# A change to a kernel

A Trainium2 kernel in Tile for eight cores. Each change is traced through the code before it is run; then its result is given, and at the end why.

## The inputs

From the reference program:

~~~python
kernel_name = 'mk_recurrent_d1_jaxref_r4_187eda'
~~~

The reference program's inputs, by name, type and shape, before any split over the cores:

~~~text
L0_attn_x: bfloat16 [2, 2048, 512]
L0_attn_norm_w: bfloat16 [512]
L0_attn_norm_b: bfloat16 [512]
L0_attn_x_proj_w: bfloat16 [256, 512]
L0_attn_dt_proj_w: bfloat16 [512, 128]
L0_attn_dt_proj_b: bfloat16 [512]
L0_attn_A_log: bfloat16 [512, 64]
L0_attn_D_param: bfloat16 [512]
L0_attn_out_proj_w: bfloat16 [512, 512]
L0_ffn_wa: bfloat16 [512, 16]
L0_ffn_rg: bfloat16 [16, 512, 256]
L0_ffn_rgb: bfloat16 [16, 256]
L0_ffn_rw1: bfloat16 [16, 512, 256]
L0_ffn_rb1: bfloat16 [16, 256]
L0_ffn_rw2: bfloat16 [16, 256, 512]
L0_ffn_rb2: bfloat16 [16, 512]
L0_ffn_sg: bfloat16 [2, 512, 256]
L0_ffn_sgb: bfloat16 [2, 256]
L0_ffn_sw1: bfloat16 [2, 512, 256]
L0_ffn_sb1: bfloat16 [2, 256]
L0_ffn_sw2: bfloat16 [2, 256, 512]
L0_ffn_sb2: bfloat16 [2, 512]
~~~

## The kernel

This version passes the check below.

~~~python
import itertools
from concourse import mybir
import concourse.bass as bass
from concourse.masks import make_identity
from concourse.kernels.custom_comms.mesh import tile_mesh_allgather_device, tile_mesh_alltoall_device
F32 = mybir.dt.float32
BF = mybir.dt.bfloat16
AF = mybir.ActivationFunctionType
ALU = mybir.AluOpType
RG = [list(range(8))]
EPS = 1e-5
NT = 16
NR = 4
ND = 5
E_R, E_S = 16, 2
def input_shard_spec():
    own = ("core_b", "hbm")
    return {
        "L0_attn_dt_proj_w": (own, None),
        "L0_attn_dt_proj_b": (own,),
        "L0_attn_A_log": (own, None),
    }
def kernel(tc, ins, outs):
    nc = tc.nc
    V, A, G, T, S = nc.vector, nc.scalar, nc.gpsimd, nc.tensor, nc.sync
    out = outs[0]
    g = {k[3:]: v[tuple(slice(None) for _ in v.shape)] for k, v in ins.items()}
    x = g["attn_x"]
    xf = x.flatten_outer_dims()
    pid = nc.partition_id()
    qoff = (pid % 4) * 128
    brow = (pid // 4) * 2048
    with tc.sbuf_pool(name="const", bufs=1) as cp, \
         tc.sbuf_pool(name="work", bufs=2) as wp, \
         tc.tile_pool(name="dram", bufs=1, space=bass.MemoryType.DRAM) as dp, \
         tc.psum_pool(name="psA", bufs=3) as psA, \
         tc.psum_pool(name="psV", bufs=3) as psV, \
         tc.psum_pool(name="psM", bufs=2) as psM:
        def mtile(shape, dtype=F32):
            return psM.tile(shape, dtype, tag="m", name="m")
        xin = {}
        def front_load(i0, n):
            W = n * 128
            xt = wp.tile([128, 2, 512], BF, name="xt")
            xo = wp.tile([128, 2, 128], BF, name="xo")
            rows = xf[bass.ds(brow + i0 * 128, W), :]
            rowso = xf[bass.ds(brow + i0 * 128, W), bass.ds(qoff, 128)]
            for o in range(2):
                S.dma_start(out=xt[64 * o:64 * o + 64, 0:n, :],
                            in_=rows.rearrange("(n t o) d -> o t n d", t=64, o=2)[o])
            for o in range(2):
                S.dma_start(out=xo[64 * o:64 * o + 64, 0:n, :],
                            in_=rowso.rearrange("(n t o) d -> o t n d", t=64, o=2)[o])
            return xt, xo
        xpw = wp.tile([128, 2, 512], BF, name="xpw", tag="big", bufs=1)
        S.dma_start(out=xpw[:], in_=g["attn_x_proj_w"].rearrange("(a p) d -> p a d", p=128))
        xin[0] = front_load(0, 2)
        A.preload_act_table_set("natural_log_exp_and_others")
        ident = cp.tile([128, 128], BF, name="ident")
        make_identity(nc, ident[:])
        ones = cp.tile([1, 128], BF, name="ones")
        V.memset(ones[:], 1.0)
        al = wp.tile([128, 64], BF, name="al", bufs=1)
        for s_ in range(4):
            S.dma_start(out=al[32 * s_:32 * s_ + 32, :], in_=g["attn_A_log"].rearrange("(h s c) n -> s h c n", h=2, s=4)[s_])
        ae = wp.tile([128, 64], BF, name="ae", bufs=1)
        A.activation(ae[:], al[:], AF.Exp)
        hm = wp.tile([128, 2, 2], F32, name="hm", bufs=1)
        for gh in range(2):
            V.tensor_reduce(hm[:, gh, :], ident[:].rearrange("p (G g h c) -> p g h G c", G=2, g=2, h=2)[:, gh], axis=mybir.AxisListType.XY, op=ALU.add)
        Ast = cp.tile([128, 2, 128], BF, name="Ast")
        for gh in range(2):
            for h in range(2):
                V.tensor_scalar(Ast[:, gh, 64 * h:64 * h + 64], ae[:], hm[:, gh, h:h + 1], -1.0, op0=ALU.mult, op1=ALU.mult)
        selq = cp.tile([64, 2, 128], BF, name="selq")
        G.memset(selq[:], 0.0)
        for h in range(2):
            V.tensor_copy(selq[:, h, h:h + 127:2], ident[0:64, 0:64])
        onec = cp.tile([64, 1], BF, name="onec")
        V.memset(onec[:], 1.0)
        nw = cp.tile([128, 4], BF, name="nw")
        nb = cp.tile([128, 4], BF, name="nb")
        dpar = cp.tile([128, 4], BF, name="dpar")
        for t_, k_ in ((nw, "attn_norm_w"), (nb, "attn_norm_b"), (dpar, "attn_D_param")):
            S.dma_start(out=t_[:], in_=g[k_].rearrange("(k p) -> p k", p=128))
        nwf = cp.tile([128, 4], F32, name="nwf")
        V.tensor_copy(nwf[:], nw[:])
        dparf = cp.tile([128, 4], F32, name="dparf")
        V.tensor_copy(dparf[:], dpar[:])
        wown = cp.tile([128, 128], BF, name="wown")
        bown = cp.tile([128, 128], BF, name="bown")
        wob = wp.tile([128, 2, 128], BF, name="wob", bufs=1)
        dtb = cp.tile([1, 128], BF, name="dtb")
        S.dma_start(out=wob[:, 0, :], in_=g["attn_norm_w"][bass.ds(qoff, 128)].partition_broadcast(128))
        S.dma_start(out=wob[:, 1, :], in_=g["attn_norm_b"][bass.ds(qoff, 128)].partition_broadcast(128))
        def perm(t2):
            return t2.rearrange("p (h s c) -> p s h c", h=2, s=4)
        for t_, k_ in ((wown, 0), (bown, 1)):
            V.tensor_copy(t_[:].rearrange("p (s h c) -> p s h c", s=4, h=2), perm(wob[:, k_, :]))
        S.dma_start(out=dtb[:], in_=g["attn_dt_proj_b"].unsqueeze(0))
        wdr = cp.tile([128, 4, 128], BF, name="wdr")
        wB = cp.tile([128, 4, 64], BF, name="wB")
        wCd = cp.tile([128, 4, 2, 64], BF, name="wCd")
        wBd = cp.tile([128, 4, 2, 64], BF, name="wBd")
        wraw = wp.tile([128, 4, 256], BF, name="wraw", tag="xsT", bufs=1)
        for k in range(4):
            ps = mtile([128, 256], BF)
            for a_ in range(2):
                T.transpose(ps[:, a_ * 128:(a_ + 1) * 128], xpw[:, a_, k * 128:(k + 1) * 128], ident[:])
            V.tensor_copy(wraw[:, k, :], ps[:])
            V.tensor_scalar(wdr[:, k, :], wraw[:, k, 0:128], nwf[:, k:k + 1], None, op0=ALU.mult)
            V.tensor_scalar(wB[:, k, :], wraw[:, k, 128:192], nwf[:, k:k + 1], None, op0=ALU.mult)
            for h in range(2):
                V.tensor_copy(wBd[:, k, h, :], wB[:, k, :])
                V.tensor_scalar(wCd[:, k, h, :], wraw[:, k, 192:256], nwf[:, k:k + 1], None, op0=ALU.mult)
        psb = mtile([128, 512])
        for k in range(4):
            T.matmul(psb[:, 0:1], wraw[:, k, 0:128], nb[:, k:k + 1], start=(k == 0), stop=(k == 3))
        bdr = cp.tile([128, 1], F32, name="bdr")
        V.tensor_copy(bdr[:], psb[:, 0:1])
        bBn = cp.tile([128, 1], F32, name="bBn")
        bCn = cp.tile([128, 1], F32, name="bCn")
        bBbc = cp.tile([1, 64], BF, name="bBbc")
        for j, (dst, lo) in enumerate(((bBn, 128), (bCn, 192))):
            psb = mtile([128, 512])
            for h in range(2):
                for k in range(4):
                    T.matmul(psb[64 * h:64 * h + 64, 0:1], wraw[:, k, lo:lo + 64], nb[:, k:k + 1], start=(k == 0), stop=(k == 3))
            V.tensor_copy(dst[:], psb[:, 0:1])
        psb = mtile([128, 512])
        for k in range(4):
            T.matmul(psb[0:1, 0:64], nb[:, k:k + 1], wraw[:, k, 128:192], start=(k == 0), stop=(k == 3))
        V.tensor_copy(bBbc[:], psb[0:1, 0:64])
        dtw = wp.tile([128, 128], BF, name="dtw", bufs=1)
        S.dma_start(out=dtw[:], in_=g["attn_dt_proj_w"])
        dtwT = cp.tile([128, 128], BF, name="dtwT")
        ps = mtile([128, 128], BF)
        T.transpose(ps[:], dtw[:], ident[:])
        V.tensor_copy(dtwT[:].rearrange("p (s h c) -> p s h c", s=4, h=2), perm(ps[:]))
        dtbp = cp.tile([1, 128], BF, name="dtbp")
        V.tensor_copy(dtbp[:].rearrange("p (s h c) -> p s h c", s=4, h=2), perm(dtb[:]))
        bdD = [dp.tile([2, 64 * 4160], BF, name=f"bdD{i}") for i in range(ND)]
        XD = [dp.tile([2, 8, 17408], BF, name=f"XD{i}") for i in range(ND)]
        bcD = [dp.tile([128, 64], BF, name=f"bcD{i}") for i in range(8)]
        zt = wp.tile([128, 512], BF, name="zt", bufs=1)
        G.memset(zt[:], 0.0)
        def zero_fill(i):
            for e in range(2):
                S.dma_start(out=XD[i][e, :, 0:16384].rearrange("g (p f) -> p g f", p=32),
                            in_=zt[0:32].unsqueeze(1).to_broadcast([32, 8, 512]))
            for h in range(2):
                S.dma_start(out=bdD[i][h, 0:64 * 4096].rearrange("(p a f) -> p a f", p=64, a=8),
                            in_=zt[0:64].unsqueeze(1).to_broadcast([64, 8, 512]))
        NB = 8
        Cw = [[cp.tile([128, 64, 32], BF, name=f"Cw{i}_{o}") for o in range(2)] for i in range(1)]
        B2s = cp.tile([128, NB, 128], BF, name="B2s")
        for i in range(1):
            for o in range(2):
                G.memset(Cw[i][o][:], 0.0)
        G.memset(B2s[:], 0.0)
        Hb = [cp.tile([128, 2 + 4096], BF, name=f"H{i}") for i in range(2)]
        p1 = cp.tile([128, 4096], BF, name="p1")
        for i in range(2):
            G.memset(Hb[i][:, 0:2], 0.0)
        carry0 = cp.tile([128, 2, 16], BF, name="carry0")
        V.memset(carry0[:], 0.0)
        def rstd(var, n, both, nm):
            v1 = wp.tile([128, n], F32, name=nm + "v1")
            V.tensor_scalar(v1[:], var, EPS, None, op0=ALU.add)
            if both:
                rv = wp.tile([128, n], F32, name=nm + "rv")
                V.reciprocal(rv[:], v1[:])
                V.tensor_tensor(rv[:], rv[:], var, op=ALU.mult)
                V.scalar_tensor_tensor(v1[:], rv[:], EPS, v1[:], op0=ALU.add, op1=ALU.mult)
            ln = wp.tile([128, n], F32, name=nm + "ln")
            A.activation(ln[:], v1[:], AF.Ln)
            r = wp.tile([128, n], F32, name=nm + "r")
            A.activation(r[:], ln[:], AF.Exp, scale=-0.5)
            return r
        fr = {}
        def front(i0, n):
            xt, xo = xin.pop(i0) if i0 in xin else front_load(i0, n)
            W = n * 128
            st = wp.tile([128, 4, 6], F32, name="st")
            mv = wp.tile([128, 4, 2], F32, name="mv")
            for j in range(n):
                V.bn_stats(st[:, j, :], xt[:, j, :])
                V.bn_aggr(mv[:, j, :], st[:, j, :])
            yield
            r = rstd(mv[:, 0:n, 1], n, True, "f")
            yield
            xs = xt
            xso = wp.tile([128, 2, 128], BF, name="xso")
            for j in range(n):
                V.tensor_scalar(xs[:, j, :], xt[:, j, :], mv[:, j, 0:1], r[:, j:j + 1], op0=ALU.subtract, op1=ALU.mult)
                V.tensor_scalar(xso[:, j, :].rearrange("p (s h c) -> p s h c", s=4, h=2), perm(xo[:, j, :]), mv[:, j, 0:1], r[:, j:j + 1], op0=ALU.subtract, op1=ALU.mult)
                yield
            G.tensor_tensor(xso[:, 0:n, :], xso[:, 0:n, :], wown[:].unsqueeze(1).to_broadcast([128, n, 128]), op=ALU.mult)
            G.tensor_tensor(xso[:, 0:n, :], xso[:, 0:n, :], bown[:].unsqueeze(1).to_broadcast([128, n, 128]), op=ALU.add)
            xsT = wp.tile([128, 4, 256], BF, name="xsT", bufs=1)
            ps = mtile([128, 4, 256], BF)
            for j in range(n):
                for k in range(4):
                    T.transpose(ps[:, k, j * 128:(j + 1) * 128], xs[:, j, k * 128:(k + 1) * 128], ident[:])
            A.activation(xsT[:, :, 0:W], ps[:, :, 0:W], AF.Copy)
            if i0 >= 2 and i0 + n < NT:
                xin[i0 + n] = front_load(i0 + n, 2)
            yield
            ps = mtile([128, 2, 256])
            Bn = wp.tile([128, 2, 64], BF, name="Bn", bufs=3)
            drT = wp.tile([128, 256], BF, name="drT", bufs=1)
            xf1 = xsT[:].rearrange("p k (n o t) -> p k n o t", n=2, o=2)[:, :, 0:n, 0, :]
            for k in range(4):
                T.matmul(ps[:, 0, 0:W], wdr[:, k, :], xsT[:, k, 0:W], start=(k == 0), stop=(k == 3))
            for k in range(4):
                T.matmul(ps[:, 1, 0:W // 2].rearrange("p (n t) -> p n t", n=n), wBd[:, k, :, :].rearrange("p h n -> p (h n)"), xf1[:, k], start=(k == 0), stop=(k == 3))
            A.activation(drT[:, 0:W], ps[:, 0, 0:W], AF.Identity, bias=bdr[:, 0:1])
            A.activation(Bn[:, 0:n, :], ps[:, 1, 0:W // 2].rearrange("p (n t) -> p n t", n=n), AF.Identity, bias=bBn[:, 0:1])
            yield
            ps = mtile([128, 256])
            for k in range(4):
                T.matmul(ps[:, 0:W], wCd[:, k, :, :].rearrange("p h n -> p (h n)"), xsT[:, k, 0:W], start=(k == 0), stop=(k == 3))
            Cn = wp.tile([128, 256], BF, name="Cn", bufs=3)
            A.activation(Cn[:, 0:W], ps[:, 0:W], AF.Identity, bias=bCn[:, 0:1])
            yield
            psq = mtile([128, 2, 64])
            for j in range(n):
                for k in range(4):
                    for h in range(2):
                        T.matmul(psq[64 * h:64 * h + 64, j, :], xsT[:, k, j * 128 + 64:j * 128 + 128], wB[:, k, :], start=(k == 0), stop=False)
                for h in range(2):
                    T.matmul(psq[64 * h:64 * h + 64, j, :], ones[:, 0:64], bBbc[:], start=False, stop=True)
            b0 = i0 % NB
            for h in range(2):
                A.activation(B2s[64 * h:64 * h + 64, b0:b0 + n, 64 * h:64 * h + 64], psq[64 * h:64 * h + 64, 0:n, :], AF.Copy)
            yield
            bcp = wp.tile([64, 2, 64], BF, name="bcp", bufs=1)
            V.tensor_tensor(bcp[:, 0:n, :], Bn[0:64, 0:n, :], Cn[0:64, 0:W].rearrange("p (n o t) -> p n o t", n=n, o=2)[:, :, 0, :], op=ALU.mult)
            psn = mtile([64, 2])
            for j in range(n):
                T.matmul(psn[:, j:j + 1], bcp[:, j, :], onec[:], start=True, stop=True)
            qs = wp.tile([64, 2], F32, name="qs", bufs=4)
            A.activation(qs[:, 0:n], psn[:, 0:n], AF.Copy)
            yield
            psz = mtile([128, 2, 128])
            for j in range(n):
                T.matmul(psz[:, j, :], drT[:, j * 128:(j + 1) * 128], dtwT[:], start=True, stop=False)
                T.matmul(psz[:, j, :], ones[:], dtbp[:], start=False, stop=True)
            rz = wp.tile([128, 2, 128], F32, name="rz", bufs=1)
            A.activation(rz[:, 0:n, :], psz[:, 0:n, :], AF.Relu)
            nz = wp.tile([128, 2, 128], F32, name="nz", bufs=1)
            A.activation(nz[:, 0:n, :], psz[:, 0:n, :], AF.Abs)
            yield
            A.activation(nz[:, 0:n, :], nz[:, 0:n, :], AF.Exp, scale=-1.0)
            A.activation(nz[:, 0:n, :], nz[:, 0:n, :], AF.Ln, bias=1.0)
            yield
            dt = wp.tile([128, 2, 128], BF, name="dt", bufs=1)
            V.tensor_tensor(dt[:, 0:n, :], rz[:, 0:n, :], nz[:, 0:n, :], op=ALU.add)
            dtx = wp.tile([128, 2, 128], BF, name="dtx", bufs=4)
            V.tensor_tensor(dtx[:, 0:n, :], dt[:, 0:n, :], xso[:, 0:n, :], op=ALU.mult)
            yield
            ps = mtile([128, 2, 192], BF)
            for j in range(n):
                T.transpose(ps[:, j, 0:128], dt[:, j, :], ident[:])
                T.transpose(ps[:, j, 128:192], dtx[0:64, j, :], ident[0:64, 0:64])
            dtD = wp.tile([128, 2, 192], BF, name="dtD")
            A.activation(dtD[:, 0:n, :], ps[:, 0:n, :], AF.Copy)
            for j in range(n):
                i = i0 + j
                S.dma_start(out=bcD[i % 8][:], in_=dtD[:, j, 128:192])
                S.dma_start(out=XD[i % ND][:].rearrange("e g (c w) -> (g c) e w", c=16)[:, :, 0:64],
                            in_=dtD[:, j, 0:128].rearrange("p (e t) -> p e t", e=2))
                for h in range(2):
                    S.dma_start(out=bdD[i % ND][h].rearrange("(t w) -> t w", t=64)[:, 0:64].rearrange("t (s c) -> t s c", s=4),
                                in_=dtx[64:128, j, :].rearrange("p (s h c) -> p h s c", s=4, h=2)[:, h])
                fr[i] = (qs, Bn, Cn, j, B2s[:, b0 + j, :], dtx)
            yield
        ysb_t = {}
        bd_t = {}
        hst = {}
        def fl(t4):
            return t4[:].rearrange("p G c t -> p (G c) t")
        def mine(k):
            return fr[k // 2], 16 * (k % 2)
        def load(i):
            X = wp.tile([128, 2, 1024], BF, name="X", bufs=2)
            for e in range(2):
                S.dma_start(out=X[:, e, :], in_=XD[i % ND][e, :, 0:16384].rearrange("g (c f) -> g c f", c=16))
            bd = wp.tile([128, 64, 64], BF, name="bd", bufs=2)
            for h in range(2):
                S.dma_start(out=bd[64 * h:64 * h + 64].rearrange("p t c -> p (t c)"), in_=bdD[i % ND][h, 0:64 * 4096].rearrange("(p f) -> p f", p=64))
            bd_t[i] = bd, X
        def pre_u1(k):
            i, gh = k // 2, k % 2
            bc = wp.tile([128, 2, 16, 64], BF, name="bc")
            src = bcD[i % 8][:].rearrange("(G r) t -> G r t", G=2)
            for h in range(2):
                r0 = 32 * gh + 16 * h
                S.dma_start(out=bc[64 * h:64 * h + 64].rearrange("p G c t -> p G (c t)"),
                            in_=src[:, r0:r0 + 16, :].rearrange("G r t -> G (r t)").partition_broadcast(64))
            hst.setdefault(k, {})["bc"] = bc
        def do_u1(k):
            qs, Bn, Cn, j, B2, dtx = fr[k // 2]
            bc = hst[k].pop("bc")
            u1 = wp.tile([128, 2, 16, 64], BF, name="u1", bufs=2)
            (V if k < 2 else G).tensor_tensor(fl(u1), fl(bc), Bn[:, j, :].unsqueeze(1).to_broadcast([128, 32, 64]), op=ALU.mult)
            hst.setdefault(k, {})["u1"] = u1
        def expo(k, e, jb):
            i, gh = k // 2, k % 2
            if jb == 0:
                hst.setdefault(k, {})[e] = wp.tile([128, 2, 16, 64], BF, name=f"E{e}", bufs=(1, 1, 2)[e])
            Eo = hst[k][e]
            X = bd_t[i][1]
            xs_ = ((0,), (1,), (0, 1))[e]
            pa = [psA.tile([128, 512], F32, name="pa") for _ in range(2)]
            for n_, o in enumerate(xs_):
                for Gi in range(2):
                    r0 = 64 * Gi
                    T.matmul(pa[Gi][:], Ast[r0:r0 + 64, gh, :], X[r0:r0 + 64, o, jb * 512:(jb + 1) * 512],
                             start=(n_ == 0), stop=(n_ == len(xs_) - 1))
            for Gi in range(2):
                A.activation(Eo[:, Gi, jb * 8:jb * 8 + 8, :].rearrange("p c t -> p (c t)"), pa[Gi][:], AF.Exp)
        def mcorr(k):
            d = hst[k]
            m = wp.tile([128, 2, 16, 64], BF, name="mm", bufs=1)
            V.tensor_tensor(fl(m), fl(d[1]), fl(d["u1"]), op=ALU.mult)
            corr = wp.tile([128, 2, 16], BF, name="corr")
            if k >= 2:
                o0 = 1 + (k % 2) * 2048
                d["cin"] = Hb[(k // 2 - 1) % 2][:, o0:o0 + 2048].rearrange("p (G c t) -> p G c t", G=2, c=16)[:, :, :, 63]
            else:
                d["cin"] = carry0[:]
            V.tensor_tensor(corr[:], d[2][:, :, :, 0], d["cin"], op=ALU.mult)
            V.memset(d[2][:, :, :, 0], 0.0)
            d["m"], d["corr"] = m, corr
        def pvm(k, b8):
            d = hst[k]
            i, gh = k // 2, k % 2
            Gi, jb = b8 // 2, b8 % 2
            js = slice(jb * 8, jb * 8 + 8)
            cb = Gi * 32 + gh * 16 + jb * 8
            pv = psV.tile([128, 8, 64], F32, name="pv")
            T.matmul(pv[:], fr[i][4], bd_t[i][0][:, :, cb:cb + 8].rearrange("p t c -> p c t"), start=True, stop=False)
            T.matmul(pv[:].rearrange("p c t -> p (c t)"), ident[:], d["m"][:, Gi, js, :].rearrange("p c t -> p (c t)"), start=False, stop=False)
            T.matmul(pv[:, :, 0], ident[:], d["corr"][:, Gi, js], start=False, stop=True)
            d["pv", b8] = pv
        def scan(k, b8):
            d = hst[k]
            Gi, jb = b8 // 2, b8 % 2
            o0 = 1 + (k % 2) * 2048 + b8 * 512
            V.tensor_tensor_scan(Hb[k // 2 % 2][:, o0:o0 + 512],
                                 d[2][:, Gi, jb * 8:jb * 8 + 8, :].rearrange("p c t -> p (c t)"),
                                 d.pop(("pv", b8))[:].rearrange("p c t -> p (c t)"), initial=0.0, op0=ALU.mult, op1=ALU.add)
        def p1f(k):
            d = hst[k]
            H = Hb[k // 2 % 2]
            o0 = (k % 2) * 2048
            pk = p1[:, o0:o0 + 2048]
            V.tensor_tensor(pk, d[0][:].rearrange("p G c t -> p (G c t)"), H[:, o0:o0 + 2048], op=ALU.mult)
            V.tensor_tensor(pk.rearrange("p (G c t) -> p G c t", G=2, c=16)[:, :, :, 0], d[0][:, :, :, 0], d["cin"], op=ALU.mult)
            hst.pop(k)
        def ccopy(i):
            qs, Bn, Cn, j, B2, dtx = fr[i]
            for o in range(2):
                for h in range(2):
                    dst = Cw[0][o][64 * h:64 * h + 64].rearrange("p (a t) m -> p a (t m)", a=4)[:, :, h:h + 15 * 34 + 1:34]
                    A.activation(dst, Cn[64 * h:64 * h + 64, j * 128 + 64 * o:j * 128 + 64 * o + 64].rearrange("p (a b) -> p a b", a=4), AF.Copy)
        def contract(i):
            qs, Bn, Cn, j, B2, dtx = fr[i]
            rd = i // 4
            if i % 4 == 0:
                ysb_t[rd] = wp.tile([128, 8, 64], BF, name="ysb", bufs=3)
            Sq = wp.tile([64, 2, 128], BF, name="Sq")
            V.tensor_scalar(Sq[:], selq[:], qs[:, j:j + 1], None, op0=ALU.mult)
            py = mtile([128, 2, 64])
            def at(base, t):
                return base.rearrange("p (gh G c t) -> p G gh c t", gh=2, G=2, c=16)[:, :, :, :, t]
            for o, src in ((1, Hb[i % 2][:, 1:4097]), (0, p1[:])):
                if o == 0:
                    for h in range(2):
                        T.matmul(py[:, 0, :], Sq[:, h, :], dtx[0:64, j, :].rearrange("p (s h c) -> p h s c", s=4, h=2)[:, h],
                                 start=(h == 0), stop=False, skip_group_check=True)
                for b in range(16):
                    for a in range(4):
                        t = a * 16 + b
                        T.matmul(py[32 * a:32 * a + 32, o, :], Cw[0][o][:, t, :], at(src, t),
                                 start=(b == 0 and o == 1), stop=(b == 15), skip_group_check=True)
            A.activation(ysb_t[rd][:, 2 * (i % 4):2 * (i % 4) + 2, :], py[:], AF.Copy)
            if i + 1 < NT:
                ccopy(i + 1)
        LAST = 2 * NT - 1
        def cycle(k):
            if k + 2 <= LAST:
                pre_u1(k + 2)
            scan(k, 0)
            fs()
            if k < LAST:
                expo(k + 1, 2, 0)
            pvm(k, 3)
            scan(k, 1)
            bs()
            if k < LAST:
                expo(k + 1, 2, 1)
            if k > 0 and k % 2 == 0:
                contract(k // 2 - 1)
            scan(k, 2)
            fs()
            expo(k, 0, 0)
            if k + 2 <= LAST:
                do_u1(k + 2)
            if k < LAST:
                mcorr(k + 1)
            bs()
            expo(k, 0, 1)
            if k % 2 and (k + 3) // 2 < NT:
                load((k + 3) // 2)
            scan(k, 3)
            fs()
            if k + 2 <= LAST:
                expo(k + 2, 1, 0)
            if k < LAST:
                pvm(k + 1, 0)
            bs()
            if k < LAST:
                pvm(k + 1, 1)
            if k + 2 <= LAST:
                expo(k + 2, 1, 1)
            p1f(k)
            fs()
            if k < LAST:
                pvm(k + 1, 2)
            bs()
        xown = cp.tile([128, 4, 512], BF, name="xown")
        xn1 = cp.tile([128, 4, 512], BF, name="xn1")
        xn1T = cp.tile([128, 4, 512], BF, name="xn1T")
        gt = cp.tile([128, 4, 512], BF, name="gt")
        def ffn():
            for rd in range(NR):
                for bb in range(2):
                    S.dma_start(out=xown[64 * bb:64 * bb + 64, rd, :],
                                in_=xf[bass.DynSlice(bb * 2048 + rd * 512 + (pid // 2) * 128 + pid % 2, 64, 2), :])
            st = wp.tile([128, 4, 6], F32, name="st")
            mv = wp.tile([128, 4, 2], F32, name="mv")
            for j in range(4):
                V.bn_stats(st[:, j, :], xown[:, j, :])
                V.bn_aggr(mv[:, j, :], st[:, j, :])
            r = rstd(mv[:, :, 1], 4, False, "o")
            for j in range(4):
                V.tensor_scalar(xn1[:, j, :], xown[:, j, :], mv[:, j, 0:1], r[:, j:j + 1], op0=ALU.subtract, op1=ALU.mult)
                ps = mtile([128, 4, 128], BF)
                for k in range(4):
                    T.transpose(ps[:, k, :], xn1[:, j, k * 128:(k + 1) * 128], ident[:])
                A.activation(xn1T[:, :, j * 128:(j + 1) * 128], ps[:], AF.Copy)
                yield
            wa = wp.tile([128, 4, 16], BF, name="wa", bufs=1)
            S.dma_start(out=wa[:], in_=g["ffn_wa"].rearrange("(k p) e -> p k e", p=128))
            psl = mtile([128, 4, 16])
            for j in range(4):
                for k in range(4):
                    T.matmul(psl[:, j, :], xn1T[:, k, j * 128:(j + 1) * 128], wa[:, k, :], start=(k == 0), stop=(k == 3))
            aff = wp.tile([128, 4, 16], F32, name="aff", bufs=1)
            A.activation(aff[:], psl[:], AF.Exp, scale=-1.0)
            V.tensor_scalar(aff[:], aff[:], 1.0, None, op0=ALU.add)
            V.reciprocal(aff[:], aff[:])
            yield
            comb = wp.tile([128, 4, 18], BF, name="comb", bufs=1)
            V.memset(comb[:], 1.0)
            oh = wp.tile([128, 2, 4, 16], BF, name="oh", bufs=1)
            ohs = wp.tile([128, 4, 16], BF, name="ohs", bufs=1)
            for j in range(4):
                m8 = wp.tile([128, 8], F32, name="m8")
                V.max(m8[:], aff[:, j, :])
                ssum = wp.tile([128, 1], F32, name="ssum")
                V.tensor_tensor(ssum[:], m8[:, 0:1], m8[:, 1:2], op=ALU.add)
                V.reciprocal(ssum[:], ssum[:])
                V.tensor_scalar(c12[:, j, :], m8[:, 0:2], ssum[:, 0:1], None, op0=ALU.mult)
                i8 = wp.tile([128, 8], mybir.dt.uint32, name="i8")
                V.max_index(i8[:], m8[:], aff[:, j, :])
                i8f = wp.tile([128, 2], F32, name="i8f")
                V.tensor_copy(i8f[:], i8[:, 0:2])
                for o in range(2):
                    V.tensor_scalar(oh[:, o, j, :], iot[:], i8f[:, o:o + 1], None, op0=ALU.is_equal)
                V.tensor_scalar(comb[:, j, 0:16], oh[:, 0, j, :], c12[:, j, 0:1], None, op0=ALU.mult)
                V.scalar_tensor_tensor(comb[:, j, 0:16], oh[:, 1, j, :], c12[:, j, 1:2], comb[:, j, 0:16], op0=ALU.mult, op1=ALU.add)
                if j % 2:
                    yield
            V.tensor_tensor(ohs[:], oh[:, 0], oh[:, 1], op=ALU.add)
            psp = mtile([128, 5, 16])
            for j in range(4):
                for jj in range(j + 1):
                    T.matmul(psp[:, j, :], (tri if jj == j else ones128)[:], ohs[:, jj, :], start=(jj == 0), stop=(jj == j))
            for jj in range(4):
                T.matmul(psp[:, 4, :], ones128[:], ohs[:, jj, :], start=(jj == 0), stop=(jj == 3))
            base = wp.tile([128, 5, 16], F32, name="base", bufs=1)
            V.tensor_copy(base[:], psp[:])
            V.tensor_tensor(base[:, 0:4, :], base[:, 0:4, :], iot512[:].unsqueeze(1).to_broadcast([128, 4, 16]), op=ALU.add)
            yield
            dstf = wp.tile([128, 2, 4], F32, name="dstf", bufs=1)
            for o in range(2):
                sel = wp.tile([128, 4, 16], F32, name="sel")
                V.tensor_tensor(sel[:], oh[:, o], base[:, 0:4, :], op=ALU.mult)
                V.tensor_reduce(dstf[:, o, :], sel[:], axis=mybir.AxisListType.X, op=ALU.add)
            V.tensor_copy(dsti[:], dstf[:])
            cntf = wp.tile([128, 1], F32, name="cntf", bufs=1)
            V.tensor_reduce(cntf[:], base[:, 4, :], axis=mybir.AxisListType.X, op=ALU.max)
            V.tensor_copy(cnti[:], cntf[:])
            for j in range(4):
                yield
                scatter(j)
            yield
            ps = mtile([18, 512], BF)
            for j in range(4):
                T.transpose(ps[:, j * 128:(j + 1) * 128], comb[:, j, :], ident[:])
            A.activation(combT[:], ps[:], AF.Copy)
            yield
            gbr = wp.tile([36, 128], BF, name="gbr", bufs=1)
            b1r = wp.tile([36, 128], BF, name="b1r", bufs=1)
            for t_, dst, rn, sn in ((gbr, gbt, "ffn_rgb", "ffn_sgb"), (b1r, b1t, "ffn_rb1", "ffn_sb1")):
                S.dma_start(out=t_[0:32, :], in_=g[rn].rearrange("e (a f) -> (e a) f", a=2))
                S.dma_start(out=t_[32:36, :], in_=g[sn].rearrange("e (a f) -> (e a) f", a=2))
                ps = mtile([128, 36], BF)
                T.transpose(ps[:], t_[:], ident[0:36, 0:36])
                A.activation(dst[:].rearrange("p e a -> p (e a)"), ps[:], AF.Copy)
            S.dma_start(out=b2[0:16, :], in_=g["ffn_rb2"])
            S.dma_start(out=b2[16:18, :], in_=g["ffn_sb2"])
            yield
        CAP = 512
        def scatter(j):
            for o in range(2):
                G.indirect_dma_start(out=Xd[:, :], out_offset=bass.IndirectOffsetOnAxis(ap=dsti[:, o, j:j + 1], axis=0),
                                     in_=xn1[:, j, :], in_offset=None)
        def zero_rows(lo, n, ees=(0, 4, 8, 12)):
            for ee in ees:
                S.dma_start(out=Xd[ee * CAP:(ee + 4) * CAP, :].rearrange("(e r) d -> r e d", e=4)[lo:lo + n],
                            in_=zt[:].unsqueeze(1).to_broadcast([128, 4, 512]))
        Xd = dp.tile([16 * CAP, 512], BF, name="Xd")
        Od = dp.tile([16 * CAP, 512], BF, name="Od")
        iot = cp.tile([128, 16], F32, name="iot")
        G.iota(iot[:], pattern=[[1, 16]], base=0, channel_multiplier=0, allow_small_or_imprecise_dtypes=True)
        iot512 = cp.tile([128, 16], F32, name="iot512")
        G.iota(iot512[:], pattern=[[CAP, 16]], base=0, channel_multiplier=0, allow_small_or_imprecise_dtypes=True)
        ones128 = cp.tile([128, 128], BF, name="ones128")
        V.memset(ones128[:], 1.0)
        tri = cp.tile([128, 128], BF, name="tri")
        G.affine_select(out=tri[:], in_=ones128[:], pattern=[[1, 128]], compare_op=ALU.is_gt, fill=0.0, base=0, channel_multiplier=-1)
        c12 = cp.tile([128, 4, 2], F32, name="c12")
        dsti = cp.tile([128, 2, 4], mybir.dt.uint32, name="dsti")
        cnti = cp.tile([128, 1], mybir.dt.uint32, name="cnti")
        combT = cp.tile([18, 512], BF, name="combT")
        gbt = cp.tile([128, 18, 2], F32, name="gbt")
        b1t = cp.tile([128, 18, 2], F32, name="b1t")
        b2 = cp.tile([18, 512], BF, name="b2")
        acc = cp.tile([128, 4, 512], F32, name="acc")
        def wload(e):
            rg, r1, ee = (g["ffn_rg"], g["ffn_rw1"], e) if e < 16 else (g["ffn_sg"], g["ffn_sw1"], e - 16)
            wg = wp.tile([128, 4, 256], BF, name="wg")
            w1 = wp.tile([128, 4, 256], BF, name="w1")
            S.dma_start(out=wg[:], in_=rg[ee].rearrange("(k p) f -> p k f", p=128))
            S.dma_start(out=w1[:], in_=r1[ee].rearrange("(k p) f -> p k f", p=128))
            return wg, w1
        def w2load(e):
            r2, ee = (g["ffn_rw2"], e) if e < 16 else (g["ffn_sw2"], e - 16)
            w2 = wp.tile([128, 2, 512], BF, name="w2", bufs=3)
            S.dma_start(out=w2[:], in_=r2[ee].rearrange("(a p) d -> p a d", p=128))
            return w2
        def xload(e, ch):
            xe = wp.tile([128, 512], BF, name="xe")
            S.dma_start(out=xe[:], in_=Xd[e * CAP + ch * 128:e * CAP + ch * 128 + 128, :])
            return xe
        def pre_routed(e, ws, xe, gp, hp):
            xeT = wp.tile([128, 4, 128], BF, name="xeT")
            ps = mtile([128, 4, 128], BF)
            for k in range(4):
                T.transpose(ps[:, k, :], xe[:, k * 128:(k + 1) * 128], ident[:])
            A.activation(xeT[:], ps[:], AF.Copy)
            yield
            pg = mtile([128, 4, 128])
            for w in range(2):
                for a in range(2):
                    for k in range(4):
                        T.matmul(pg[:, 2 * w + a, :], ws[w][:, k, a * 128:(a + 1) * 128], xeT[:, k, :], start=(k == 0), stop=(k == 3))
            for w, b_, d_ in ((0, gbt, gp), (1, b1t, hp)):
                for a in range(2):
                    A.activation(d_[:, a, :], pg[:, 2 * w + a, :], AF.Identity, bias=b_[:, e, a:a + 1])
            yield
        def pre_shared(e, ws, gp, hp):
            for w_, b_, d_ in ((ws[0], gbt, gp), (ws[1], b1t, hp)):
                for a in range(2):
                    pg = mtile([128, 512])
                    for k in range(4):
                        T.matmul(pg[:], w_[:, k, a * 128:(a + 1) * 128], xn1T[:, k, :], start=(k == 0), stop=(k == 3))
                    A.activation(d_[:, a, :], pg[:], AF.Identity, bias=b_[:, e, a:a + 1])
                    yield
        def out_routed(e, ch, y, w2):
            po = mtile([128, 512])
            for a in range(2):
                T.matmul(po[:], y[:, a, :], w2[:, a, :], start=(a == 0), stop=(a == 1))
            ob = wp.tile([128, 512], BF, name="ob")
            A.activation(ob[:], po[:], AF.Copy)
            S.dma_start(out=Od[e * CAP + ch * 128:e * CAP + ch * 128 + 128, :], in_=ob[:])
            yield
        def moe():
            ws = wload(16)
            for ph in range(2):
                es = [16, 17, 0, 1, 2, 3] if ph == 0 else list(range(4, 16))
                yh = wp.tile([128, 2, 3072], BF, name="yh", tag="big", bufs=1)
                view = {}
                off = 0
                for e in es:
                    n = 1024 if e >= 16 else 256
                    view[e] = [yh[:, q, off:off + n].rearrange("p (a t) -> p a t", a=2) for q in range(2)]
                    off += n
                xe = xload(es[0], 0) if es[0] < 16 else None
                for n_, e in enumerate(es):
                    nxt = es[n_ + 1] if n_ + 1 < len(es) else (4 if ph == 0 else None)
                    wn = wload(nxt) if nxt is not None else None
                    xn = xload(nxt, 0) if nxt is not None and nxt < 16 and n_ + 1 < len(es) else None
                    if e >= 16:
                        yield from pre_shared(e, ws, *view[e])
                    else:
                        yield from pre_routed(e, ws, xe, *view[e])
                    ws, xe = wn, xn
                A.activation(yh[:, 0, :], yh[:, 0, :], AF.Gelu)
                if ph == 1:
                    overflow()
                A.preload_act_table_set("natural_log_exp_and_others")
                w2n = w2load(es[0])
                w2s = []
                for n_, e in enumerate(es):
                    gp, hp = view[e]
                    V.tensor_tensor(gp, gp, hp, op=ALU.mult)
                    if n_ == 0:
                        yield
                        yield
                    w2, w2n = w2n, (w2load(es[n_ + 1]) if n_ + 1 < len(es) else None)
                    if e >= 16:
                        w2s.append(w2)
                        if e == 17:
                            yield
                            for j in range(4):
                                for hf in range(2):
                                    cs = slice(hf * 256, hf * 256 + 256)
                                    ts = slice(j * 128, j * 128 + 128)
                                    po = mtile([128, 256])
                                    T.matmul(po[:], ident[:], xn1[:, j, cs], start=True, stop=False)
                                    T.matmul(po[:], combT[:, ts], b2[:, cs], start=False, stop=False)
                                    for q in range(2):
                                        for a in range(2):
                                            T.matmul(po[:], view[16 + q][0][:, a, ts], w2s[q][:, a, cs], start=False, stop=(q == 1 and a == 1))
                                    A.activation(acc[:, j, cs], po[:], AF.Copy)
                                    yield
                    else:
                        yield from out_routed(e, 0, gp, w2)
        def overflow():
            cnt = nc.values_load(cnti[0:1, 0:1], min_val=0, max_val=512)
            with tc.If(cnt > 128):
                for ch in range(1, CAP // 128):
                    zero_rows(ch * 128, 128)
                for j in range(4):
                    scatter(j)
                for ch in range(1, CAP // 128):
                    for e in range(16):
                        yo = wp.tile([128, 2, 2, 128], BF, name="yo", bufs=1)
                        for _ in pre_routed(e, wload(e), xload(e, ch), yo[:, 0], yo[:, 1]):
                            pass
                        A.activation(yo[:, 0], yo[:, 0], AF.Gelu)
                        V.tensor_tensor(yo[:, 0], yo[:, 0], yo[:, 1], op=ALU.mult)
                        for _ in out_routed(e, ch, yo[:, 0], w2load(e)):
                            pass
        def ffn_gate():
            gts = []
            def gather(j):
                gs = []
                for o in range(2):
                    gg = wp.tile([128, 512], BF, name=f"gg{o}")
                    G.indirect_dma_start(out=gg[:], out_offset=None, in_=Od[:, :],
                                         in_offset=bass.IndirectOffsetOnAxis(ap=dsti[:, o, j:j + 1], axis=0))
                    gs.append(gg)
                gts.append(gs)
            gather(0)
            gather(1)
            for _ in range(5):
                yield
            for j in range(4):
                for o in range(2):
                    V.scalar_tensor_tensor(acc[:, j, :], gts[j][o][:], c12[:, j, o:o + 1], acc[:, j, :], op0=ALU.mult, op1=ALU.add)
                if j + 2 < 4:
                    gather(j + 2)
                yield
                ex = wp.tile([128, 512], F32, name="ex", bufs=1)
                A.activation(ex[:], acc[:, j, :], AF.Exp, scale=-1.0)
                A.activation(ex[:], ex[:], AF.Ln, bias=1.0)
                A.activation(ex[:], ex[:], AF.Exp, scale=-1.0)
                yield
                V.tensor_tensor(gt[:, j, :], acc[:, j, :], ex[:], op=ALU.mult)
                yield
        WoTp = cp.tile([128, 4, 512], BF, name="WoTp")
        WoTD = cp.tile([128, 4, 512], BF, name="WoTD")
        def prep_out():
            wo = wp.tile([128, 4, 512], BF, name="wo", tag="big", bufs=1)
            S.dma_start(out=wo[:], in_=g["attn_out_proj_w"].rearrange("(a p) d -> p a d", p=128))
            for k in range(4):
                ps = mtile([128, 4, 128], BF)
                for a in range(4):
                    T.transpose(ps[:, a, :], wo[:, a, k * 128:(k + 1) * 128], ident[:])
                V.tensor_scalar(WoTD[:, k, :], ps[:].rearrange("p a o -> p (a o)"), dparf[:, k:k + 1], None, op0=ALU.mult)
                yield
            for qp in range(2):
                for h in range(2):
                    ps = mtile([128, 4, 128], BF)
                    for a in range(4):
                        for q2 in range(2):
                            d0 = (2 * qp + q2) * 128 + h * 64
                            T.transpose(ps[64 * q2:64 * q2 + 64, a, :], wo[:, a, d0:d0 + 64], ident[:])
                    V.tensor_copy(WoTp[:, qp * 2 + h, :], ps[:].rearrange("p a o -> p (a o)"))
                    yield
        def xd_part(rd, po):
            for k in range(4):
                T.matmul(po[:], xn1T[:, k, rd * 128:(rd + 1) * 128], WoTD[:, k, :], start=(k == 0), stop=False, skip_group_check=True)
            return po
        def finish(rd):
            ys = ysb_t.pop(rd)
            yr = wp.tile([128, 8, 64], BF, name="yr")
            tile_mesh_alltoall_device(tc, yr[:], ys[:], replica_groups=RG)
            for _ in range(8):
                yield
            if rd == NR - 1:
                po = xd_part(rd, psV.tile([128, 512], F32, name="po", tag="pv"))
            yT = wp.tile([128, 4, 128], BF, name="yT")
            ps = mtile([128, 4, 128], BF)
            for rp in range(4):
                T.transpose(ps[:, rp, :], yr[:, 2 * rp:2 * rp + 2, :].rearrange("p r c -> p (r c)"), ident[:])
            V.tensor_copy(yT[:], ps[:])
            yield
            if rd < NR - 1:
                po = xd_part(rd, mtile([128, 512]))
            for bb in range(2):
                for qp in range(2):
                    for h in range(2):
                        lhs = yT[:, bb * 2 + qp, :].rearrange("p (t h) -> p h t", h=2)[:, h, :]
                        T.matmul(po[64 * bb:64 * bb + 64, :], lhs, WoTp[:, qp * 2 + h, :], start=False, stop=(qp == 1 and h == 1), skip_group_check=True)
            yield
            sg = wp.tile([128, 512], F32, name="sg", tag="ex", bufs=1)
            V.tensor_tensor(sg[:], po[:], gt[:, rd, :], op=ALU.mult)
            res = wp.tile([128, 512], BF, name="res")
            V.tensor_tensor(res[:], sg[:], xown[:, rd, :], op=ALU.add)
            allr = wp.tile([128, 8, 512], BF, name="allr", tag="big", bufs=1)
            tile_mesh_allgather_device(tc, allr[:], res[:], "R p f -> S p R f", replica_groups=RG)
            if rd < NR - 1:
                for _ in range(6):
                    yield
            for bb in range(2):
                S.dma_start(out=out[bb, rd * 512:(rd + 1) * 512, :].rearrange("(tt t o) d -> t tt o d", t=64, o=2),
                            in_=allr[64 * bb:64 * bb + 64].rearrange("p (tt o) d -> p tt o d", o=2))
        def back():
            for ee in range(0, 16, 4):
                zero_rows(0, 128, (ee,))
                yield
            yield from ffn()
            yield from prep_out()
            yield from moe()
            yield from ffn_gate()
            for rd in range(NR):
                while done[0] < 8 * rd + 8:
                    yield
                yield from finish(rd)
        def fronts():
            for i0 in range(4, NT, 2):
                if i0 < ND:
                    for i in range(i0, min(i0 + 2, ND)):
                        zero_fill(i)
                yield from front(i0, 2)
                while done[0] < 2 * i0 - 8:
                    waiting[0] = True
                    yield
                waiting[0] = False
            waiting[0] = True
            while True:
                yield
        done = [-1]
        waiting = [False]
        fq, bq = fronts(), back()
        def fs():
            next(fq)
            if waiting[0]:
                next(bq, None)
        def bs():
            next(bq, None)
        def need(i):
            while i < NT and i not in fr:
                next(fq)
        f0 = front(0, 2)
        next(f0)
        xin[2] = front_load(2, 2)
        zero_fill(0)
        zero_fill(1)
        for _ in f0:
            pass
        load(0)
        pre_u1(0)
        pre_u1(1)
        do_u1(0)
        do_u1(1)
        zero_fill(2)
        zero_fill(3)
        f1 = front(2, 2)
        fq = itertools.chain(f1, fq)
        with tc.manual_schedule(engines={mybir.EngineType.PE, mybir.EngineType.Activation, mybir.EngineType.DVE, mybir.EngineType.SP, mybir.EngineType.Pool}):
            for k, e in ((0, 1), (0, 2), (1, 1)):
                for jb in range(2):
                    expo(k, e, jb)
                    next(fq)
                if (k, e) == (0, 2):
                    mcorr(0)
            ccopy(0)
            for b8 in range(3):
                pvm(0, b8)
            load(1)
            for k in range(2 * NT):
                if k > 0:
                    need(k // 2 + 1 + k % 2)
                cycle(k)
                done[0] = k
            contract(NT - 1)
            done[0] = 2 * NT
            for _ in bq:
                pass
~~~

## The check

Each version is built for the chip and then run in the instruction-level simulator with its race detector on. The run must end, and the outputs must be finite and agree with the reference within bounds. A version can fail by a data race, a semaphore race, a deadlock, NaN or inf, wrong values, a read of memory that it has not written, or a refusal by the build. The simulator fills memory that was never written with NaN and refuses most reads of bytes that still belong to an earlier tile. Tile gives a tile its slot at its first write; tiles of one tag take their slots in the order in which the code first writes them, while other ready work may be reordered; a deadlock over slots is found when the kernel is built.

## Change 1, to the kernel above

~~~diff
--- before.py
+++ after.py
@@ -33,8 +33,8 @@
     with tc.sbuf_pool(name="const", bufs=1) as cp, \
          tc.sbuf_pool(name="work", bufs=2) as wp, \
          tc.tile_pool(name="dram", bufs=1, space=bass.MemoryType.DRAM) as dp, \
-         tc.psum_pool(name="psA", bufs=3) as psA, \
-         tc.psum_pool(name="psV", bufs=3) as psV, \
+         tc.psum_pool(name="psA", bufs=2) as psA, \
+         tc.psum_pool(name="psV", bufs=2) as psV, \
          tc.psum_pool(name="psM", bufs=2) as psM:
         def mtile(shape, dtype=F32):
             return psM.tile(shape, dtype, tag="m", name="m")
@@ -195,8 +195,6 @@
                 V.tensor_scalar(xs[:, j, :], xt[:, j, :], mv[:, j, 0:1], r[:, j:j + 1], op0=ALU.subtract, op1=ALU.mult)
                 V.tensor_scalar(xso[:, j, :].rearrange("p (s h c) -> p s h c", s=4, h=2), perm(xo[:, j, :]), mv[:, j, 0:1], r[:, j:j + 1], op0=ALU.subtract, op1=ALU.mult)
                 yield
-            G.tensor_tensor(xso[:, 0:n, :], xso[:, 0:n, :], wown[:].unsqueeze(1).to_broadcast([128, n, 128]), op=ALU.mult)
-            G.tensor_tensor(xso[:, 0:n, :], xso[:, 0:n, :], bown[:].unsqueeze(1).to_broadcast([128, n, 128]), op=ALU.add)
             xsT = wp.tile([128, 4, 256], BF, name="xsT", bufs=1)
             ps = mtile([128, 4, 256], BF)
             for j in range(n):
@@ -217,6 +215,8 @@
             A.activation(drT[:, 0:W], ps[:, 0, 0:W], AF.Identity, bias=bdr[:, 0:1])
             A.activation(Bn[:, 0:n, :], ps[:, 1, 0:W // 2].rearrange("p (n t) -> p n t", n=n), AF.Identity, bias=bBn[:, 0:1])
             yield
+            G.tensor_tensor(xso[:, 0:n, :], xso[:, 0:n, :], wown[:].unsqueeze(1).to_broadcast([128, n, 128]), op=ALU.mult)
+            G.tensor_tensor(xso[:, 0:n, :], xso[:, 0:n, :], bown[:].unsqueeze(1).to_broadcast([128, n, 128]), op=ALU.add)
             ps = mtile([128, 256])
             for k in range(4):
                 T.matmul(ps[:, 0:W], wCd[:, k, :, :].rearrange("p h n -> p (h n)"), xsT[:, k, 0:W], start=(k == 0), stop=(k == 3))
@@ -312,14 +312,13 @@
             Eo = hst[k][e]
             X = bd_t[i][1]
             xs_ = ((0,), (1,), (0, 1))[e]
-            pa = [psA.tile([128, 512], F32, name="pa") for _ in range(2)]
+            pa = psA.tile([128, 2, 512], F32, name="pa")
             for n_, o in enumerate(xs_):
                 for Gi in range(2):
                     r0 = 64 * Gi
-                    T.matmul(pa[Gi][:], Ast[r0:r0 + 64, gh, :], X[r0:r0 + 64, o, jb * 512:(jb + 1) * 512],
+                    T.matmul(pa[:, Gi, :], Ast[r0:r0 + 64, gh, :], X[r0:r0 + 64, o, jb * 512:(jb + 1) * 512],
                              start=(n_ == 0), stop=(n_ == len(xs_) - 1))
-            for Gi in range(2):
-                A.activation(Eo[:, Gi, jb * 8:jb * 8 + 8, :].rearrange("p c t -> p (c t)"), pa[Gi][:], AF.Exp)
+            A.activation(Eo[:, :, jb * 8:jb * 8 + 8, :].rearrange("p G c t -> p G (c t)"), pa[:], AF.Exp)
         def mcorr(k):
             d = hst[k]
             m = wp.tile([128, 2, 16, 64], BF, name="mm", bufs=1)
@@ -393,11 +392,12 @@
             if k + 2 <= LAST:
                 pre_u1(k + 2)
             scan(k, 0)
+            pvm(k, 2)
             fs()
             if k < LAST:
                 expo(k + 1, 2, 0)
+            scan(k, 1)
             pvm(k, 3)
-            scan(k, 1)
             bs()
             if k < LAST:
                 expo(k + 1, 2, 1)
@@ -414,21 +414,19 @@
             expo(k, 0, 1)
             if k % 2 and (k + 3) // 2 < NT:
                 load((k + 3) // 2)
+            if k < LAST:
+                pvm(k + 1, 0)
             scan(k, 3)
             fs()
             if k + 2 <= LAST:
                 expo(k + 2, 1, 0)
             if k < LAST:
-                pvm(k + 1, 0)
+                pvm(k + 1, 1)
             bs()
-            if k < LAST:
-                pvm(k + 1, 1)
             if k + 2 <= LAST:
                 expo(k + 2, 1, 1)
             p1f(k)
             fs()
-            if k < LAST:
-                pvm(k + 1, 2)
             bs()
         xown = cp.tile([128, 4, 512], BF, name="xown")
         xn1 = cp.tile([128, 4, 512], BF, name="xn1")
@@ -504,9 +502,6 @@
             cntf = wp.tile([128, 1], F32, name="cntf", bufs=1)
             V.tensor_reduce(cntf[:], base[:, 4, :], axis=mybir.AxisListType.X, op=ALU.max)
             V.tensor_copy(cnti[:], cntf[:])
-            for j in range(4):
-                yield
-                scatter(j)
             yield
             ps = mtile([18, 512], BF)
             for j in range(4):
@@ -523,6 +518,9 @@
                 A.activation(dst[:].rearrange("p e a -> p (e a)"), ps[:], AF.Copy)
             S.dma_start(out=b2[0:16, :], in_=g["ffn_rb2"])
             S.dma_start(out=b2[16:18, :], in_=g["ffn_sb2"])
+            for j in range(4):
+                yield
+                scatter(j)
             yield
         CAP = 512
         def scatter(j):
@@ -624,15 +622,15 @@
                 if ph == 1:
                     overflow()
                 A.preload_act_table_set("natural_log_exp_and_others")
-                w2n = w2load(es[0])
+                w2q = [w2load(es[0]), w2load(es[1])]
                 w2s = []
+                for _ in range(3):
+                    yield
                 for n_, e in enumerate(es):
                     gp, hp = view[e]
                     V.tensor_tensor(gp, gp, hp, op=ALU.mult)
-                    if n_ == 0:
-                        yield
-                        yield
-                    w2, w2n = w2n, (w2load(es[n_ + 1]) if n_ + 1 < len(es) else None)
+                    yield
+                    w2 = w2q.pop(0)
                     if e >= 16:
                         w2s.append(w2)
                         if e == 17:
@@ -651,6 +649,8 @@
                                     yield
                     else:
                         yield from out_routed(e, 0, gp, w2)
+                    if n_ + 2 < len(es):
+                        w2q.append(w2load(es[n_ + 2]))
         def overflow():
             cnt = nc.values_load(cnti[0:1, 0:1], min_val=0, max_val=512)
             with tc.If(cnt > 128):
@@ -677,20 +677,23 @@
                                          in_offset=bass.IndirectOffsetOnAxis(ap=dsti[:, o, j:j + 1], axis=0))
                     gs.append(gg)
                 gts.append(gs)
+            for _ in range(6):
+                yield
             gather(0)
+            yield
             gather(1)
             for _ in range(5):
                 yield
             for j in range(4):
                 for o in range(2):
                     V.scalar_tensor_tensor(acc[:, j, :], gts[j][o][:], c12[:, j, o:o + 1], acc[:, j, :], op0=ALU.mult, op1=ALU.add)
-                if j + 2 < 4:
-                    gather(j + 2)
                 yield
                 ex = wp.tile([128, 512], F32, name="ex", bufs=1)
                 A.activation(ex[:], acc[:, j, :], AF.Exp, scale=-1.0)
                 A.activation(ex[:], ex[:], AF.Ln, bias=1.0)
                 A.activation(ex[:], ex[:], AF.Exp, scale=-1.0)
+                if j + 2 < 4:
+                    gather(j + 2)
                 yield
                 V.tensor_tensor(gt[:, j, :], acc[:, j, :], ex[:], op=ALU.mult)
                 yield
@@ -813,7 +816,7 @@
                 if (k, e) == (0, 2):
                     mcorr(0)
             ccopy(0)
-            for b8 in range(3):
+            for b8 in range(2):
                 pvm(0, b8)
             load(1)
             for k in range(2 * NT):
~~~

### Trace

1. The hunks in order.
- `psA` and `psV` go from 3 bufs to 2; `psM` stays at 2.
- `front`: the two G multiplies/adds on `xso` move behind the `Bn` yield.
- `expo`: two one-bank tiles become one `[128, 2, 512]` F32 tile, read by one `A.activation`.
- `cycle`: `pvm(k, 2)` moves into its own cycle, `pvm(k, 3)` goes after `scan(k, 1)`, and `pvm(k + 1, 0)` and `pvm(k + 1, 1)` move; the start issues two `pvm` instead of three. Tag `pv`.
- `ffn`: the four `scatter(j)` go to the end.
- `moe`: `w2` becomes a two-deep queue (tag `w2`, 3 slots), with new yields.
- `ffn_gate`: the gathers move, with new yields. Tags `gg0`, `gg1`.

2. PSUM size. A `pa` tile is 2*512*4 = 4096 bytes, two banks; 2 slots give 4 banks. `psV` takes 2 and `psM` 2. The total is 8 of 8 banks, as before.

3. Legality of `expo`. Each matmul writes `pa[:, Gi, :]`, one bank of 512 fp32. Row tile 0 (`r0 = 0`) writes only bank half 0, row tile 64 only half 1, so no bank takes writes from two row tiles; that is the hazard the Trainium skill names on its PSUM page. The interleaved groups of e=2 start in different banks, so neither `start` clears the other. The ACT read spans two banks; the skill's advanced-details page says that one instruction may read several banks. The output `Eo[:, :, jb*8:jb*8+8, :]` with `(c t)` merges to [128, 2, 512], matching the input. Closed.

4. `pv` slots. Do two slots suffice in program order? Start: pvm(0,0), pvm(0,1) fill both. Cycle 0: scan 0 frees one, pvm 2 takes it; scan 1, pvm 3; scan 2, then pvm(1,0) takes the slot of b8=2; scan 3, then pvm(1,1) takes that of b8=3. Every allocation follows the scan that frees it. `mcorr(k + 1)` stands before `pvm(k + 1, 0)`, so `d["m"]` and `d["corr"]` exist. In the last cycle (k=31) `pvm(31, 2)` and `pvm(31, 3)` run and nothing is issued for 32. `po` with `tag="pv"` is only made once `done[0]` is 32. For odd k, `load((k + 3) // 2)` still follows `pvm(k, 3)` and `expo(k, 0, 1)`, the last readers of the reused `bd`, `X`. Closed.

5. `xso`. The first reader after the G pair is `V.tensor_tensor(dtx..., xso...)`, several yields later. The only other writer, `V.tensor_scalar(xso...)`, comes before. Closed.

6. `scatter`. It reads `dsti` and `xn1`, both written earlier, and writes `Xd`. The first `xload(0, 0)` comes in `moe`, after `ffn` and `prep_out`. The yields in `ffn` stay at 4+1+2+1+7 = 15. Closed.

7. `w2` slots. Phase 0: 16 and 17 loaded, expert 0 takes slot three at the end of n_=0. Load of 1 at the end of n_=1 reuses the slot of 16, after the shared matmuls on `w2s[q]`. Each later load follows the `out_routed` that releases its slot. No blocked slot here.

8. Gathers. `gather(j + 2)` still follows the `scalar_tensor_tensor` that last reads `gts[j]`. Slots of `gg` close. What the moves and queue do change is the number of yields, and `back()` is paced by `next(bq)`. Question: does anything need `back()` to have reached a point by a given cycle?

9. Yes: `ysb_t[rd] = wp.tile([128, 8, 64], BF, name="ysb", bufs=3)`. Four rounds share three slots. `ysb` of round 3 is first written by `A.activation(ysb_t[rd]...)` in `contract(12)`, issued in cycle 26 by `contract(k // 2 - 1)`. It needs the slot of round 0, whose last reader is `tile_mesh_alltoall_device(tc, yr[:], ys[:], ...)` in `finish(0)`. So `finish(0)` must be issued before the contract of cycle 26.

10. Yields of `back()` before `finish(0)`.
- zero_rows 4, `ffn` 15, `prep_out` 8.
- `moe` pre part: phase 0, two shared at 4 and four routed at 2 = 16; phase 1, twelve at 2 = 24.
- `moe` post part before: phase 0, 2 + (1 + 8) + 4 = 15; phase 1, 2 + 12 = 14. After: phase 0, 3 + 6 + 9 + 4 = 22; phase 1, 3 + 12 + 12 = 27. So `moe` goes from 69 to 89.
- `ffn_gate` before: 5 + 12 = 17. After: 6 + 1 + 5 + 12 = 24.
- Total: 113 before, 140 after. With `done[0] >= 8` long met, the all-to-all is issued by call 114 before and call 141 after.

11. Calls of `next(bq)` available. `bs()` gives 4 a cycle: cycles 0 to 25 give 104, plus the one in cycle 26 before `contract`, 105. `fs()` adds one only if `waiting[0]`. A front has 13 yields. `f1` gets 6 nexts at the start, 4 in cycle 0 and 3 in `need(2)` at k=1. From cycle 1 each front takes 13 `fs()` calls: front(4) cycles 1 to the first call of 4; front(6) to the second of 7; front(8) to the third of 10; front(10) to the end of 13; front(12) to the first of 17; front(14) to the second of 20.

12. The wait conditions. After front(6), done is 6 against 4; after front(8), 9 against 8; after front(10), 13 against 12; after front(12), 16 against 16: none waits. After front(14) in cycle 20, done is 19 < 20, so `waiting` is set for the third and fourth `fs()`: 2 calls. From cycle 21 `waiting` stays True: cycles 21 to 25 give 20. Cycle 26 has one `fs()` before its contract. Extra: 23. Total before `contract(12)`: 105 + 23 = 128.

13. Comparison. The old 114 is within 128, so the old code issues the all-to-all 14 calls early, consistent with its passing. The new need of 141 exceeds 128 by 13. At call 128 `back()` stands at the end of the five yields after `gather(1)`; all of the `for j in range(4)` gate loop is still to come.

14. Could the later all-to-all still run ahead on another engine? `manual_schedule` covers PE, Activation, DVE, SP and Pool, so each keeps program order. ACT stops at the `contract(12)` copy. The gate loop's `gather(2)` needs a `gg` slot freed by a V add, and that add stands on DVE behind scans that read exponentials from ACT issued after the stopped copy. The path to the all-to-all is thus held by the very instruction that waits for it. The slot of round 0 can never free first; this is a cycle over slots, independent of timing.

15. Rank. Steps 2 to 8 found no fault in banks, shapes, order or reads. Step 13 is certain on every schedule: `ysb` of round 3 is first written before the instruction that releases round 0. As slot deadlocks are found when the kernel is built, the forecast is a deadlock at build.

Verdict before the run: it deadlocks (chance of passing: 4 in 100).

### Result

The version deadlocked.

~~~text
concourse.bass_interp.DeadlockException: Deadlock detected!
Tile ysb_8093 (needed by I-8227, InstActivation from kernel.py::387) is waiting for a slot of tag 'ysb' (without tag= or offset=, a tile's tag is its name) of pool 'work' (bufs=3); all of that tag's slots are held by ysb_2676, ysb_4316, ysb_927.
Tile pa_8270 (needed by I-8271, InstMatmult from kernel.py::319) is waiting for a slot of tag 'pa' (without tag= or offset=, a tile's tag is its name) of pool 'psA' (bufs=2); all of that tag's slots are held by pa_8236, pa_8259.
Tile X_8351 (needed by I-8352, InstDMACopy from kernel.py::288) is waiting for a slot of tag 'X' (without tag= or offset=, a tile's tag is its name) of pool 'work' (bufs=2); all of that tag's slots are held by X_7712, X_8025.
Tile gg0_8290 (needed by I-8293, InstDMACopy from kernel.py::676) is waiting for a slot of tag 'gg0' (without tag= or offset=, a tile's tag is its name) of pool 'work' (bufs=2); all of that tag's slots are held by gg0_8053, gg0_8251.
If the tiles on a line above must be live at the same time, raise bufs= for their tag or give some of them another tag.
Core 0, ins I-8228, InstActivation from kernel.py::366 deadlocked waiting for instruction I-8227, InstActivation from kernel.py::387 to start in instruction I-8228
Core 0, ins I-8229, InstActivation from kernel.py::366 deadlocked waiting for instruction I-8228, InstActivation from kernel.py::366 to start in instruction I-8229
Core 0, ins I-8230, InstActivation from kernel.py::366 deadlocked waiting for instruction I-8229, InstActivation from kernel.py::366 to start in instruction I-8230
Core 0, ins I-8239, InstActivation from kernel.py::321 deadlocked waiting for instruction I-8231, InstActivation from kernel.py::366 to start in instruction I-8239
Core 0, ins I-8248, InstActivation from kernel.py::692 deadlocked waiting for instruction I-8239, InstActivation from kernel.py::321 to start in instruction I-8248
[cut]
~~~

## Trying a fix

Steps 9 to 15 found this fault: ysb_8093 is round 3's tile, first written by I-8227 at line 387, and ysb_927, ysb_2676 and ysb_4316 hold all three slots. Round 3 needs a slot that does not depend on `finish(0)`.

~~~diff
--- before.py
+++ after.py
@@ -369,5 +369,5 @@
             rd = i // 4
             if i % 4 == 0:
-                ysb_t[rd] = wp.tile([128, 8, 64], BF, name="ysb", bufs=3)
+                ysb_t[rd] = wp.tile([128, 8, 64], BF, name="ysb", tag="rz" if rd == NR - 1 else "ysb", bufs=1 if rd == NR - 1 else 3)
             Sq = wp.tile([64, 2, 128], BF, name="Sq")
             V.tensor_scalar(Sq[:], selq[:], qs[:, j:j + 1], None, op0=ALU.mult)
~~~

Rounds 0 to 2 fill the three `ysb` slots. Round 3 takes the `rz` slot, also 1024 bytes a partition; `need(14)` forces `front(14)`, its last user, to be issued before cycle 26. The yields no longer matter to `ysb`. A fourth `ysb` slot would add 1024 bytes to an SBUF that a rough sum puts near 208 KiB. The remaining risk is a fault hidden by the later `finish` calls; tiles that `back()` holds across a yield show none. Chance of passing: 88 in 100.

The patched version passed the check.

The run confirms that the build no longer stops on tile slots and that the outputs pass; the patched version was not run on a chip. It shows neither how many calls of `back()` come before `contract(12)` nor that a fourth `ysb` slot would not fit. The patch cures the fault and keeps all of change 1. It gives up only the separate slot of `rz`. Another mend is fewer added yields.

## Why change 1 failed

Tile makes the first write of a tile wait for the release of the tile that held its slot. When that release is issued later, on a path that engines in program order reach only through the waiting write, no order of execution exists. Before the change the same three slots were safe, because the all-to-all of `finish(0)` was issued 14 calls ahead of the copy. The counts come from the code.

On a chip. The build stops while the instructions are being ordered, so no program exists and nothing reaches a chip.

The trace in hindsight. The forecast of the trace was right. Steps 9 to 13 decided it, and their counts hold when recounted, as do the 13 yields of a front.

Step 14 is false in one detail: "`gather(2)` needs a `gg` slot freed by a V add, and that add stands on DVE behind scans that read exponentials from ACT issued after the stopped copy". The j=0 add follows `scan(26, 2)`, whose exponentials were issued in cycle 25. By id order `gg0_8251` is `gather(2)` and holds its slot. The waiting `gg0_8290` is `gather(3)`, whose slot waits for the j=1 add, and that add stands behind the `gt` multiply that reads `ex`. The cycle itself stands.

Step 7 also errs in a detail without weight: the load of expert 2 needs no `out_routed` to free its slot, since the shared matmuls release the slots of both 16 and 17.

To carry over. When a change adds yields to a generator that other code steps a fixed number of times, recount the calls made before each reuse of a tile slot whose release that generator issues.
